# A change to a kernel

A Trainium2 kernel in raw Bass. Each change is traced through the code before it is run; then its result is given, and at the end why.

## The inputs

From the reference program:

~~~python
kernel_name = 'mk_metaformer_d1_conv_nchw384_r4_7182b7'
~~~

The reference program's inputs, by name, type and shape:

~~~text
x: float32 [32, 96, 56, 56]
L0_conv_Wf: float32 [384, 96]
L0_conv_bf: float32 [384]
L0_conv_Wv: float32 [384, 96]
L0_conv_bv: float32 [384]
L0_conv_Wp: float32 [96, 384]
L0_conv_bp: float32 [96]
L0_conv_sim_alpha: float32 [1]
L0_conv_sim_beta: float32 [1]
L0_ffn_W1: float32 [384, 96]
L0_ffn_b1: float32 [384]
L0_ffn_W2: float32 [96, 384]
L0_ffn_b2: float32 [96]
~~~

## The kernel

This version passes the check below. Parts that the changes do not touch are left out, as marked.

~~~python
import numpy as np
import concourse.bass as bass
from concourse import mybir
from contextlib import ExitStack
IMAGES, C, SIDE = 32, 96, 56
PIX = SIDE * SIDE
QS = SIDE // 2
QN = QS * QS
HEADS, HD, CENTERS = 8, 48, 16
D = HEADS * HD
HM = HEADS * CENTERS
ROWS_T = 4
T = QS // ROWS_T
TN = ROWS_T * QS
PW = QS // 4
AREA = PW * PW
HALF = PIX // 2
TA = 4
NA, NB = TA * TN, (T - TA) * TN
GROUPS, GSIZE = 5, IMAGES // 5
GQ = GSIZE * 4
XB = 4
BODY = 2 * XB
BODIES = GQ // BODY
F = 4 * C
FC = F // 128
G1, G2 = F // GROUPS, C // GROUPS
HT = QN // 2
BTILES = 6
EPS_C, EPS_T, EPS_Q, QB = 1e-6, 1e-5, 1e-5, 128.0
QCLIP = float(np.float32(QB - EPS_Q))
NORM_FLOOR = 1e-24
LOADS = 14
POOL_SETS = 7
DVE_SUMS, DVE_SIGNS, DVE_ALL = 4, 20, 24
CONSTS = {}
def shape_constants():
    parts = {"ident": np.eye(128), "ones": np.ones((128, 128))}
    j, m = np.meshgrid(np.arange(HM), np.arange(HM), indexing="ij")
    same = j // CENTERS == m // CENTERS
    parts["first"] = np.where(same & (j < m), 1.0, 0.0) - np.eye(HM)
    p = np.arange(128)
# ... lines 43 to 50 left out
SHAPE_CONSTANTS = shape_constants()
def build(nc, x, Wf, bf, Wv, bv, Wp, bp, alpha, beta, W1, b1, W2, b2, consts, out):
    f32, f16, bf16 = mybir.dt.float32, mybir.dt.float16, mybir.dt.bfloat16
    ALU, ACT, AX = mybir.AluOpType, mybir.ActivationFunctionType, mybir.AxisListType
    ctx = ExitStack()
    with ctx:
        def sb(name, shape, dt=f32):
            return ctx.enter_context(nc.sbuf_tensor(name, shape, dt))
        def sem(name):
            return ctx.enter_context(nc.semaphore(name))
        ps = ctx.enter_context(nc.psum_tensor("ps", [128, 8, 512], f32))
        xbuf = sb("xbuf", [C, XB, HALF])
        tok = sb("tok", [C + 2, GQ, 2, QN], f16)
        xnT = sb("xnT", [TN, 4, T, C + 1])
        xn = sb("xn", [C + 1, 2, QN])
        cenx = sb("cenx", [C + 1, 4, CENTERS])
        cbd = sb("cbd", [C, 2, 4, 2, CENTERS])
        csq = sb("csq", [C, 2, HM])
        cn2 = sb("cn2", [HM, 2])
        cinv = sb("cinv", [HM, 2])
        qT = sb("qT", [HM, C + 1])
        Q = sb("Q", [C + 1, 2, HM])
# ... lines 73 to 96 left out
        cst = sb("cst", [128, SHAPE_CONSTANTS.shape[1]])
# ... lines 98 to 101 left out
        wfT = sb("wfT", [C + 1, D])
        V = sb("V", [C + 1, 4, 2, C + 1])
# ... lines 104 to 109 left out
        alphac, betac = sb("alphac", [HM, 1]), sb("betac", [TN, 1])
        def const(name, rows=128):
            at, n = CONSTS[name]
            return cst[0:rows, at:at + n]
        def bank(b, rows, n, at=0):
            return ps[0:rows, b, at:at + n]
        def pair(b, rows, n):
            return ps[0:rows, b:b + 2, :].rearrange("p b n -> p (b n)")[:, 0:n]
        ident, ones = const("ident"), const("ones")
        y32 = tok[:, :, :, :].rearrange("p q s n -> p (q s n)").bitcast(f32).rearrange("p (q n) -> p q n", n=QN)
        gel = turns[:, 0:3 * FC * HT].rearrange("p (s n) -> p s n", s=3)
        parts = turns[:, 3 * FC * HT:].bitcast(f16).rearrange("p (s n) -> p s n", s=5)
        ghi, glo = parts[:, 0:3, :], parts[:, 3:5, :]
        xq = turns[0:C, 3 * FC * HT:3 * FC * HT + 2 * QN].rearrange("p (s n) -> p s n", s=2)
        simT = turns[0:HM, 3 * FC * HT + 2 * QN:3 * FC * HT + 3 * QN]
        fin = turns[0:C, 0:2 * HALF].rearrange("p (s n) -> p s n", s=2)
        room = [0]
        def early(rows, *shape):
            n = int(np.prod(shape))
            a = y32.rearrange("p q n -> p (q n)")[0:rows, room[0]:room[0] + n]
            room[0] += n
            names = "abc"[:len(shape)]
            return a.rearrange(f"p ({' '.join(names)}) -> p {' '.join(names)}", **dict(zip(names, shape)))
# ... lines 133 to 136 left out
        NAMES = """x_side x_T x_stats x_sum x_dif x_half x_d2 x_v x_var x_rstd x_shift x_norm0 x_norm xn_ps0 xn_ps xn_copied0 xn_copied cen_x cen_f cen_bd
            cen_sq q_ps cen_n2 cen_inv q_scaled q_T q_done s_ps n2_done n2_floor n_newton0 n_square0 n_part0 n_factor0 n_newton1
            n_square1 n_part1 n_slope1 n_curve1 n_factor1 n_inverse cos_done sig_done top_done eq_done
            eqT_ps eqT_copied first_ps sim_done simT_ps0 simT_ps simT_copied0 simT_copied u_ps u_done a_ps a_rden a_done o_ps0 o_ps t_done
            t_T t_stats t_sum t_dif t_half t_d2 t_v t_var t_rstd t_shift t_norm0 t_norm n_ps0 n_ps n_hi0 n_hi n_lo0 n_lo y_clip final""".split()
        S = {n: sem("s_" + n) for n in NAMES}
        f_ps, f_sq = sem("f_ps"), sem("f_sq")
        h_ps, h_max = sem("h_ps"), sem("h_max")
        bh_ps, b_gelu, b_high, b_hi, b_mid, b_lo, by_ps, b_y, b_ymax = (
            sem(n) for n in ("bh_ps", "b_gelu", "b_high", "b_hi", "b_mid", "b_lo", "by_ps", "b_y", "b_ymax"))
        x_in = [sem(f"x_in{j}") for j in range(XB)]
        t_out = [sem(f"t_out{j}") for j in range(XB)]
        f_in = [sem(f"f_in{i}") for i in range(2)]
        f_out = [sem(f"f_out{i}") for i in range(2)]
        g_max, g_T, g_row, g_all, g_eps, g_rec, g_scale, g_bound = (sem(n) for n in ("g_max", "g_T", "g_row", "g_all", "g_eps", "g_rec", "g_scale", "g_bound"))
        w_loaded, pe_set, dve_set, pool_set = sem("w_loaded"), sem("pe_set"), sem("dve_set"), sem("pool_set")
        BANKS = ((0, TA, 0, NA, "0"), (TA, T, NA, QN, ""))
        def reached(eng, s, n):
            if n > 0:
                eng.wait_ge(s, n)
        def done(eng, name, q):
            reached(eng, S[name], q + 1)
        X, M, A, R = 4, 3, 2, 0
        FFN, FINAL = "ffn", "final"
        def pipeline(eng, g, part, steps):
            left_out = {"first": FINAL, "middle": None, "last": FFN}[part]
            steps = [s[:3] for s in steps if left_out is None or left_out not in s]
            def slots(js, body, runs):
                for j in js:
                    for phase, lag, step in steps:
                        d = j - lag + phase
                        if runs(j - lag, d):
                            step(d % BODY, g * GQ + body * BODY + d, body * BODY + d, g * BODIES + body + d // BODY)
            if part == "last":
                slots(range(BODY + 1), 0, lambda n, d: n >= 0 and d < BODY)
                return
            slots(range(-X if part == "first" else 0, BODY), 0, lambda n, d: d >= 0 and (n >= 0 or part == "first"))
            for b in range(1, BODIES):
                slots(range(BODY), b, lambda n, d: True)
            slots([BODY], BODIES - 1, lambda n, d: n < BODY)
        def second_pass(eng, g, steps):
            def slots(js, body, runs):
                for j in js:
                    for lag, step in steps:
                        d = j - lag
                        if runs(d):
                            step(d % BTILES, g * (2 * GQ) + body * BTILES + d, body * (BTILES // 2) + d // 2)
            bodies = 2 * GQ // BTILES
            slots(range(BTILES), 0, lambda d: d >= 0)
            for b in range(1, bodies):
                slots(range(BTILES), b, lambda d: True)
            slots(range(BTILES, BTILES + max(lag for lag, _ in steps)), bodies - 1, lambda d: d < BTILES)
        def y_tile(k, place):
            return y32[0:C, bass.ds(place, 1), k % 2 * HT:(k % 2 + 1) * HT].rearrange("c a n -> c (a n)")
        def image_rows(k, lo=0, n=QS):
            v = xbuf[:, k // 2, :].rearrange("c (r w) -> c r w", w=SIDE)
            return v[:, lo:lo + n, k % 2 * QS:(k % 2 + 1) * QS]
        def heads(ap):
            return ap.rearrange("p (h m) -> p h m", m=CENTERS)
        def over_centers(ap):
            return ap.unsqueeze(2).broadcast_to([TN, T * HEADS, CENTERS])
        block = ctx.enter_context(nc.Block())
        @block.sync
        def _(sp):
            per_row = [(cst[:, :], consts), (w1[:, :, :], W1[0:G1 * GROUPS, :].rearrange("(g r) c -> r g c", g=GROUPS)),
                       (w2[:, :, :], W2[0:G2 * GROUPS, :].rearrange("(g r) f -> r g f", g=GROUPS)),
                       (wf[:, :, 0:C], Wf.rearrange("(k r) c -> r k c", k=4)),
# ... lines 204 to 209 left out
                       (b2c[:, :], b2.rearrange("(c a) -> c a", a=1)), (bpc[:, :], bp.rearrange("(c a) -> c a", a=1)),
                       (alphac[:, :], alpha.rearrange("(c a) -> c a", a=1).broadcast_to([HM, 1])),
                       (betac[:, :], beta.rearrange("(c a) -> c a", a=1).broadcast_to([TN, 1]))]
            assert len(per_row) == LOADS
# ... lines 214 to 218 left out
            def half(a, image, j):
                return a[bass.ds(image + j // 2, 1), j % 2, :, :].rearrange("a c n -> c (a n)")
            def load(src, image, j):
                sp.dma_start(xbuf[:, j, :], half(src, image, j)).then_inc(x_in[j], 16)
            def store(image, j):
                sp.dma_start(half(o_half, image, j), xbuf[:, j, :]).then_inc(t_out[j], 16)
            def load_t(image, j):
                sp.dma_start(fin[:, j % 2, :], half(o_half, image, j)).then_inc(f_in[j % 2], 16)
            def store_final(g, b, j):
                done(sp, "final", g * GQ - GQ + b * BODY + (2 * j + 1))
                sp.dma_start(half(o_half, g * GSIZE - GSIZE + b * (XB // 2), j), fin[:, j % 2, :]).then_inc(f_out[j % 2], 16)
            def final_stored(g, b, j):
                sp.wait_ge(f_out[j % 2], ((g * BODIES + b) * 2 + (j // 2 + 1 - 2 * BODIES)) * 16)
# ... lines 232 to 245 left out
            def begin(g):
                reached(sp, by_ps, g * (2 * GQ))
                for j in range(2):
                    load_t(g * GSIZE - GSIZE, j)
            def group(g, part):
                for b in range(BODIES - 1):
                    body(g, b, part, False)
                body(g, BODIES - 1, part, True)
# ... lines 254 to 272 left out
        def _(pool):
# ... lines 274 to 281 left out
            def means(a, at):
                return a[:, :, at:at + 2].rearrange("p t j -> p j t")
            def moments(s, eps):
                def step(k, q, place, use):
                    b = k % 2
                    a, w = st[s][:, b, :, :], mo[s][:, b, :, :]
                    done(pool, s + "_stats", q)
                    done(pool, s + "_norm", q - 2)
                    nc.gpsimd.tensor_tensor(w[:, 0:4:2, :], means(a, 1), means(a, 4), ALU.add).then_inc(S[s + "_sum"], 1)
                    nc.gpsimd.tensor_tensor(w[:, 1, :], a[:, :, 1], a[:, :, 4], ALU.subtract).then_inc(S[s + "_dif"], 1)
                    done(pool, s + "_sum", q)
                    nc.gpsimd.tensor_scalar(w[:, 6, :], w[:, 2, :], 1.0 / C, eps, ALU.mult, ALU.add).then_inc(S[s + "_v"], 1)
                    done(pool, s + "_dif", q)
                    nc.gpsimd.tensor_scalar(w[:, 3:5, :], w[:, 0:2, :], -0.5, 0.0, ALU.mult, ALU.add)\
                        .then_inc(S[s + "_half"], 1)
                    done(pool, s + "_half", q)
                    nc.gpsimd.tensor_tensor(w[:, 5, :], w[:, 4, :], w[:, 4, :], ALU.mult).then_inc(S[s + "_d2"], 1)
                    done(pool, s + "_v", q)
                    done(pool, s + "_d2", q)
                    nc.gpsimd.tensor_tensor(w[:, 7, :], w[:, 5, :], w[:, 6, :], ALU.add).then_inc(S[s + "_var"], 1)
                    done(pool, s + "_var", q)
                    nc.gpsimd.tensor_tensor(w[:, 8, :], w[:, 7, :], halfpow[0:TN, 0:T], ALU.pow).then_inc(S[s + "_rstd"], 1)
                    done(pool, s + "_rstd", q)
                    nc.gpsimd.tensor_tensor(w[:, 9, :], w[:, 3, :], w[:, 8, :], ALU.mult).then_inc(S[s + "_shift"], 1)
                return step
            def center_squares(k, q, place, use):
                b = k % 2
                done(pool, "cen_bd", q)
                done(pool, "q_ps", q - 2)
                v = cbd[:, b, :, :, :].rearrange("c k h m -> c (k h m)")
                nc.gpsimd.tensor_tensor(csq[:, b, :], v, v, ALU.mult).then_inc(S["cen_sq"], 1)
            def norm_guess(k, q, place, use):
                done(pool, "n2_done", q)
                nc.gpsimd.tensor_scalar(n2c[:, :], n2[:, :], NORM_FLOOR, 0.0, ALU.max, ALU.add).then_inc(S["n2_floor"], 1)
                done(pool, "n2_floor", q)
                done(pool, "cos_done", q - 1)
                i32 = mybir.dt.int32
                nc.gpsimd.tensor_scalar(ninv[:, :].bitcast(i32), n2c[:, :].bitcast(i32), -0.5, float(0x5F3759DF),
                                        ALU.mult, ALU.add).then_inc(S["n_newton0"], 1)
            def newton(k, q, place, use):
                done(pool, "n_newton0", q)
                nc.gpsimd.tensor_tensor(ny2[:, :], ninv[:, :], ninv[:, :], ALU.mult).then_inc(S["n_square0"], 1)
                done(pool, "n_square0", q)
                nc.gpsimd.tensor_tensor(nxy[:, :], ny2[:, :], n2c[:, :], ALU.mult).then_inc(S["n_part0"], 1)
                done(pool, "n_part0", q)
                nc.gpsimd.tensor_scalar(nxy[:, :], nxy[:, :], -0.5, 1.5, ALU.mult, ALU.add).then_inc(S["n_factor0"], 1)
                done(pool, "n_factor0", q)
                nc.gpsimd.tensor_tensor(ninv[:, :], ninv[:, :], nxy[:, :], ALU.mult).then_inc(S["n_newton1"], 1)
# ... lines 330 to 342 left out
            def center_norms(k, q, place, use):
                b = k % 2
                done(pool, "cen_n2", q)
                done(pool, "q_done", q - 2)
                nc.gpsimd.tensor_tensor(cinv[:, b:b + 1], cn2[:, b:b + 1], halfpow[0:HM, 0:1], ALU.pow).then_inc(S["cen_inv"], 1)
            def marks(k, q, place, use):
                done(pool, "top_done", q)
                done(pool, "eqT_ps", q - 1)
                nc.gpsimd.tensor_tensor(heads(eq[:, :]), heads(sig[:, k % 2, :]), over_centers(top[:, :]), ALU.subtract)\
                    .then_inc(S["eq_done"], 1)
            def clipped(g, part):
                def step(k, q, place, use):
                    if isinstance(place, int) and place == 0:
                        pool.wait_ge(g_bound, 2 * g)
                    for d in range(3 * place, 3 * place + 3) if part == "last" else (place,):
                        y = y32[0:C, bass.ds(d, 1), :].rearrange("c a n -> c (a n)")
                        nc.gpsimd.tensor_scalar(y, y, bound[0:C, 0:1], bound[0:C, 1:2], ALU.min, ALU.max)\
                            .then_inc(S["y_clip"], 1)
                return step
            def attention(g, part):
                return [(X, 1, moments("x", EPS_C)), (M, 1, norm_guess), (M, 1, newton), (M, 1, cubic),
                         (X, 1, center_squares), (R, 0, clipped(g, part), FINAL), (X, 1, center_norms),
                        (A, 0, marks), (R, 0, moments("t", EPS_T), FFN)]
            def group(g, part):
                pipeline(pool, g, part, attention(g, part))
                def middle_chunk(k, i, place):
                    reached(pool, b_gelu, i + 1)
                    reached(pool, by_ps, i - 2)
                    nc.gpsimd.tensor_copy(ghi[:, k % 3, HT:2 * HT], gel[:, k % 3, HT:2 * HT]).then_inc(b_mid, 1)
                second_pass(pool, g, [(0, middle_chunk)])
            group(0, "first")
# ... lines 374 to 377 left out
        def _(act):
            def normalise(s, b0, part):
                t0, t1, _, _, end = BANKS[part]
                def step(k, q, place, use):
                    if part == 0:
                        done(act, s + "_shift", q)
                        if s == "x":
                            done(act, "u_ps", q - 4)
                        else:
                            done(act, "n_ps", q - 2)
                    m = mo[s][:, k % 2, :, :]
                    for t in range(t0, t1):
                        dst = xnT[:, k % 4, t, 0:C] if s == "x" else nT[:, k % 2, t, 0:C]
                        ins = nc.scalar.activation(dst, bank(b0 + part, TN, C, (t - t0) * C), ACT.Identity,
                                                   bias=m[:, 9, t:t + 1], scale=m[:, 8, t:t + 1])
                    ins.then_inc(S[s + "_norm" + end], 1)
                return step
            def gather(k, q, place, use):
                if k % 2 == 0:
                    act.wait_ge(x_in[k // 2], use * 16 + 16)
                done(act, "x_T", q - 2)
                nc.scalar.copy(xq[:, k % 2, :].rearrange("c (r w) -> c r w", w=QS), image_rows(k))\
                    .then_inc(S["x_side"], 1)
            def copy_x(part):
                _, _, lo, hi, end = BANKS[part]
                def step(k, q, place, use):
                    done(act, "xn_ps" + end, q)
                    if part == 0:
                        done(act, "s_ps", q - 2)
                    nc.scalar.copy(xn[:, k % 2, lo:hi], bank(part, C + 1, hi - lo))\
                        .then_inc(S["xn_copied" + end], 1)
                return step
            def squares(t0, t1):
                def step(k, q, place, use):
                    if t0 == 0:
                        done(act, "n2_done", q - 1)
                    for t in range(t0, t1):
                        reached(act, f_ps, q * T + t + 1)
                        nc.scalar.activation(sq[:, t, :], bank(2 + t % 2, TN, D), ACT.Square).then_inc(f_sq, 1)
                return step
            def sigmoid(k, q, place, use):
                done(act, "cos_done", q)
                done(act, "sim_done", q - 2)
                nc.scalar.activation(sig[:, k % 2, :], cosb[:, :], ACT.Sigmoid, bias=betac[:, :]).then_inc(S["sig_done"], 1)
            def copy_eq(k, q, place, use):
                done(act, "eqT_ps", q)
                done(act, "first_ps", q - 1)
                nc.scalar.activation(eqT[:, :], ps[:, 4, :].bitcast(bf16)[:, 0:QN], ACT.Relu, bias=ones[0:HM, 0:1],
                                     scale=2.0 ** 127).then_inc(S["eqT_copied"], 1)
            def copy_sim(part):
                _, _, lo, hi, end = BANKS[part]
                def step(k, q, place, use):
                    done(act, "simT_ps" + end, q)
                    if part == 0:
                        done(act, "o_ps", q - 1)
                    nc.scalar.copy(simT[:, lo:hi], bank(4 + part, HM, hi - lo)).then_inc(S["simT_copied" + end], 1)
                return step
            def n_high(half, part):
                _, _, lo, hi, end = BANKS[half]
                def step(k, q, place, use):
                    done(act, "n_ps" + end, q)
                    if part != "first" and half == 0:
                        done(act, "final", q - GQ)
                    o = tok[:, bass.ds(place, 1), 0, lo:hi].rearrange("p a n -> p (a n)")
                    nc.scalar.copy(o, bank(6 + half, C + 2, hi - lo)).then_inc(S["n_hi" + end], 1)
                return step
            def attention(part):
                return [(R, 1, normalise("t", 6, 1), FFN), (A, 1, copy_sim(0)), (R, 1, n_high(0, part), FFN),
                        (A, 1, copy_sim(1)), (R, 1, n_high(1, part), FFN), (X, 1, normalise("x", 0, 0)),
                        (X, 1, normalise("x", 0, 1)), (X, 1, copy_x(0)), (X, 1, copy_x(1)),
                        (A, 0, sigmoid), (M, 0, squares(0, 2)), (X, 0, gather), (M, 0, squares(2, 5)),
                        (A, 0, copy_eq), (M, 0, squares(5, 7)), (R, 0, normalise("t", 6, 0), FFN)]
            act.wait_ge(w_loaded, 16 * LOADS)
            def group(g, part):
                pipeline(act, g, part, attention(part))
                if part != "first":
                    for i in range(2):
                        act.wait_ge(f_out[i], g * (16 * GSIZE))
                def gelu(k, i, place):
                    reached(act, bh_ps, i + 1)
                    reached(act, b_lo, i - 2)
                    h = 3 - 3 * (k % 2)
                    nc.scalar.activation(gel[:, k % 3, :].rearrange("p (c n) -> p c n", c=FC), ps[:, h:h + 3, 0:HT],
                                         ACT.Gelu, scale=scale[:, 0:1]).then_inc(b_gelu, 1)
                    reached(act, by_ps, i - 2)
                    nc.scalar.activation(ghi[:, k % 3, 2 * HT:], ps[:, h + 2, 0:HT], ACT.Gelu, scale=scale[:, 0:1])\
                        .then_inc(b_high, 1)
                def y_out(k, i, place):
                    if isinstance(place, int) and place == GQ - 2 and k % 2 == 1:
                        nc.scalar.activation(ahead[:, :], ones[:, 0:1], ACT.Sigmoid)
                    reached(act, by_ps, i + 1)
                    nc.scalar.activation(y_tile(k, place), bank(6 + k % 2, C, HT), ACT.Identity, bias=b2c[:, :])\
                        .then_inc(b_y, 1)
                nc.scalar.activation(ahead[:, :], ones[:, 0:1], ACT.Gelu)
                act.wait_ge(g_scale, 2 * g + 1)
                second_pass(act, g, [(0, gelu), (3, y_out)])
            group(0, "first")
            for g in range(1, GROUPS):
                group(g, "middle")
            pipeline(act, GROUPS, "last", attention("last"))
        @block.vector
        def _(dve):
            count = [0]
            def step(ins):
                count[0] += 1
                ins.then_inc(dve_set, 1)
                dve.wait_ge(dve_set, count[0])
            v = nc.vector
            dve.wait_ge(w_loaded, 16 * LOADS)
            dve.wait_ge(pool_set, POOL_SETS)
            step(v.tensor_copy(ident16[:, :], ident))
            step(v.tensor_copy(first16[:, :], const("first")))
            for w, gt, total, mean, n in ((w1, gt1, wsum1, wmean1, G1 * C), (w2, gt2, wsum2, wmean2, G2 * F)):
                step(v.reduce_sum(total[:, :], w[:, :, :], AX.X))
            assert count[0] == DVE_SUMS
            dve.wait_ge(pe_set, 1)
            step(v.tensor_scalar(wmean1[:, :], bank(0, G1, GROUPS), 1.0 / (G1 * C), None, ALU.mult))
            step(v.tensor_scalar(wmean2[:, :], bank(1, G2, GROUPS), 1.0 / (G2 * F), None, ALU.mult))
            for w, gt, mean, rows, n in ((w1, gt1, wmean1, G1, C), (w2, gt2, wmean2, G2, F)):
                m = mean[:, :].unsqueeze(2).broadcast_to([rows, GROUPS, n])
                step(v.tensor_tensor(gt[:, :, :], w[:, :, :], m, ALU.is_gt))
                step(v.tensor_tensor(w[:, :, :], w[:, :, :], m, ALU.is_lt))
                step(v.tensor_tensor(w[:, :, :], gt[:, :, :], w[:, :, :], ALU.subtract))
            step(v.tensor_copy(wfT[:, :], bank(2, C + 1, D)))
            wpT = bank(3, C, D).rearrange("r (k o) -> r k o", k=4)
            for h in range(2):
                step(v.tensor_scalar(wph[:, :, h, :], wpT, const("head_of_row", C)[:, h:h + 1], None, ALU.mult))
            step(v.tensor_copy(V[:, :, :, C:C + 1].rearrange("c k h o -> c k (h o)"),
                               const("last_row", C + 1).unsqueeze(1).broadcast_to([C + 1, 4, 2])))
            r, m = slice(C, C + 2), const("bias_part")
            step(v.tensor_copy(b1h[r, :], b1s[r, :]))
            step(v.tensor_tensor(b1l[r, :], b1s[r, :], b1h[r, :], ALU.subtract))
            step(v.tensor_scalar(b1l[r, :], b1l[r, :], m[r, 1:2], None, ALU.mult))
            step(v.scalar_tensor_tensor(w1T[r, :], b1h[r, :], m[r, 0:1], b1l[r, :], ALU.mult, ALU.add))
            assert count[0] == DVE_SIGNS
# ... lines 513 to 517 left out
            step(v.tensor_copy(w2T[:, :, 0:G2 * GROUPS],
                               bank(7, 128, FC * C).rearrange("f (c o) -> f c o", c=FC)[:, :, 0:G2 * GROUPS]))
            assert count[0] == DVE_ALL
            def second_scale(g):
                largest_of_row(2 * g, 1)
                group_scale(2 * g, 1)
            def stats(s, b0, g=0):
                def step(k, q, place, use):
                    if s == "t" and place == 0 and g > 0:
                        second_scale(g)
                    done(dve, s + "_T", q)
                    done(dve, s + "_rstd", q - 2)
                    for t in range(T):
                        src = bank(b0, TN, C, t * C) if t < TA else bank(b0 + 1, TN, C, (t - TA) * C)
                        last_one = v.bn_stats(st[s][:, k % 2, t, :], src)
                    last_one.then_inc(S[s + "_stats"], 1)
                return step
            def pooled(k, q, place, use):
                done(dve, "xn_copied", q)
                done(dve, "u_done", q - 4)
                blocks = xn[:, k % 2, :].rearrange("c (a r b w) -> c a b r w", a=4, r=PW, b=4)
                v.tensor_reduce(cenx[:, k % 4, :].rearrange("c (a b) -> c a b", a=4), blocks, AX.XY, ALU.add)\
                    .then_inc(S["cen_x"], 1)
            def centers(k, q, place, use):
                done(dve, "cen_f", q)
                done(dve, "q_ps", q - 2)
                f = bank(0, C, 4 * CENTERS).rearrange("r (k m) -> r k m", k=4)
                mask = const("head_of_row", C)
                v.tensor_tensor(cbd[:, k % 2, :, :, :], f.unsqueeze(2).broadcast_to([C, 4, 2, CENTERS]),
                                mask.unsqueeze(1).unsqueeze(3).broadcast_to([C, 4, 2, CENTERS]), ALU.mult)\
                    .then_inc(S["cen_bd"], 1)
            def center_floor(k, q, place, use):
                done(dve, "q_ps", q)
                done(dve, "cen_inv", q - 2)
                v.tensor_scalar(cn2[:, k % 2:k % 2 + 1], bank(0, HM, 1, 64), NORM_FLOOR * AREA * AREA, None, ALU.max)\
                    .then_inc(S["cen_n2"], 1)
            def q_scaled(k, q, place, use):
                done(dve, "cen_inv", q)
                v.tensor_scalar(qT[:, :], bank(0, HM, C + 1, 128), cinv[:, k % 2:k % 2 + 1], alphac[:, :],
                                ALU.mult, ALU.mult).then_inc(S["q_scaled"], 1)
            def q_placed(k, q, place, use):
                done(dve, "q_T", q)
                done(dve, "s_ps", q - 2)
                v.tensor_copy(Q[:, k % 2, :], bank(0, C + 1, HM, 256)).then_inc(S["q_done"], 1)
            def norms(t0, t1):
                def step(k, q, place, use):
                    reached(dve, f_sq, q * T + t1)
                    if t0 == 0:
                        done(dve, "n2_floor", q - 1)
                    ins = v.reduce_sum(n2[:, t0 * HEADS:t1 * HEADS],
                                       sq[:, t0:t1, :].rearrange("p t (h d) -> p (t h) d", d=HD), AX.X)
                    if t1 == T:
                        ins.then_inc(S["n2_done"], 1)
                return step
            def cosine(k, q, place, use):
                done(dve, "s_ps", q)
                done(dve, "n_inverse", q)
                done(dve, "sig_done", q - 1)
                v.tensor_tensor(heads(cosb[:, :]), heads(pair(2, TN, T * HM)), over_centers(ninv[:, :]), ALU.mult)\
                    .then_inc(S["cos_done"], 1)
            def maxima(k, q, place, use):
                done(dve, "sig_done", q)
                v.tensor_reduce(top[:, :], heads(sig[:, k % 2, :]), AX.X, ALU.max).then_inc(S["top_done"], 1)
            def masked(k, q, place, use):
                done(dve, "first_ps", q)
                done(dve, "u_ps", q - 2)
                v.scalar_tensor_tensor(sim[:, k % 2, :], pair(4, TN, T * HM), -1.0, sig[:, k % 2, :],
                                       ALU.is_equal, ALU.mult).then_inc(S["sim_done"], 1)
            def summed(k, q, place, use):
                done(dve, "u_ps", q)
                done(dve, "a_ps", q - 1)
                sums = cenx[:, k % 4, :].unsqueeze(1).broadcast_to([C + 1, HEADS, CENTERS])
                v.scalar_tensor_tensor(uT[:, :, 0, :], sums, 1.0 / AREA, heads(bank(4, C + 1, HM)), ALU.mult, ALU.add)\
                    .then_inc(S["u_done"], 1)
            def denominators(k, q, place, use):
                done(dve, "a_ps", q)
                v.reciprocal(rden[:, :], bank(5, HM, 1, C)).then_inc(S["a_rden"], 1)
            def shares(k, q, place, use):
                done(dve, "a_rden", q)
                done(dve, "o_ps", q - 1)
                v.tensor_scalar(aggp[:, :], bank(5, HM, C), rden[:, :], None, ALU.mult).then_inc(S["a_done"], 1)
            def residual(half):
                _, _, lo, hi, end = BANKS[half]
                def step(k, q, place, use):
                    done(dve, "o_ps" + end, q)
                    o = bank(4 + half, C, hi - lo).rearrange("c (r w) -> c r w", w=QS)
                    t = image_rows(k, lo // QS, (hi - lo) // QS)
                    ins = v.scalar_tensor_tensor(t, o, bpc[:, :], t, ALU.add, ALU.add)
                    if half == 1:
                        ins.then_inc(S["t_done"], 1)
                return step
            def n_low(half):
                _, _, lo, hi, end = BANKS[half]
                def step(k, q, place, use):
                    done(dve, "n_hi" + end, q)
                    high, low = (tok[:, bass.ds(place, 1), i, lo:hi].rearrange("p a n -> p (a n)") for i in range(2))
                    v.tensor_tensor(low, bank(6 + half, C + 2, hi - lo), high, ALU.subtract).then_inc(S["n_lo" + end], 1)
                return step
            def h_largest(u0, u1):
                def step(k, q, place, use):
                    for u in range(u0, u1):
                        reached(dve, h_ps, q * (2 * FC) + u + 1)
                        o = hmax[:, bass.ds(place * (2 * FC) + u, 1)]
                        v.tensor_reduce(o, bank(6 + u % 2, 128, HT), AX.X, ALU.max, apply_absolute_value=True)\
                            .then_inc(h_max, 1)
                    if u1 == 2 * FC and place == GQ - 1:
                        reached(dve, h_max, (q + 1) * (2 * FC))
                        largest(hmax[:, :], 0, 128)
                return step
            def largest(src, i, rows):
                v.tensor_reduce(gam[0:rows, i, 0:1], src, AX.X, ALU.max).then_inc(g_max, 1)
            def largest_of_row(n, i):
                dve.wait_ge(g_T, n)
                v.tensor_reduce(gam[0:1, i, 1:2], bank(7, 1, 128), AX.X, ALU.max).then_inc(g_row, 1)
            def group_scale(n, i):
                dve.wait_ge(g_all, n)
                v.tensor_scalar(den[:, i, 0:1], bank(7, 128, 1, 128), EPS_Q, None, ALU.add).then_inc(g_eps, 1)
                dve.wait_ge(g_eps, n)
                v.reciprocal(den[:, i, 1:2], den[:, i, 0:1]).then_inc(g_rec, 1)
                dve.wait_ge(g_rec, n)
                v.tensor_scalar(scale[:, i:i + 1], den[:, i, 1:2], QB, None, ALU.mult).then_inc(g_scale, 1)
                if i == 1:
                    v.tensor_scalar(bound[:, 0:1], den[:, i, 0:1], QCLIP / QB, None, ALU.mult).then_inc(g_bound, 1)
                    v.tensor_scalar(bound[:, 1:2], den[:, i, 0:1], -QCLIP / QB, None, ALU.mult).then_inc(g_bound, 1)
            def y_of(place):
                return y32[0:C, bass.ds(place, 1), :].rearrange("c a n -> c (a n)")
            def finish(part):
                def one(k, q, place, use):
                    if k % 2 == 0:
                        dve.wait_ge(f_in[k // 2 % 2], use * 32 + (k // 4 + 1 - 2 * BODIES) * 16)
                    done(dve, "y_clip", q - GQ)
                    t = fin[:, k // 2 % 2, k % 2 * QN:(k % 2 + 1) * QN]
                    v.scalar_tensor_tensor(t, y_of(place), scale[0:C, 1:2], t, ALU.mult, ALU.add).then_inc(S["final"], 1)
                def step(k, q, place, use):
                    for d in range(3 * place, 3 * place + 3):
                        one(d % BODY, GROUPS * GQ + d, d, GROUPS * BODIES + d // BODY)
                return step if part == "last" else one
            def attention(g, part):
                return [(M, 1, norms(TA, T)), (R, 1, n_low(0), FFN), (R, 1, n_low(1), FFN), (A, 1, summed),
                         (R, 1, h_largest(0, 2), FFN), (A, 1, denominators), (A, 1, shares),
                         (R, 1, h_largest(2, 3), FFN), (R, 1, h_largest(3, 5), FFN),
                         (X, 1, pooled), (M, 1, cosine), (X, 1, centers), (A, 1, residual(0)),
                         (R, 1, h_largest(5, 6), FFN), (A, 1, residual(1)), (X, 1, center_floor),
                         (A, 0, maxima), (X, 1, q_scaled), (R, 0, stats("t", 6, g), FFN),
                         (X, 1, q_placed), (M, 0, norms(0, TA)),
                         (X, 0, stats("x", 0)), (A, 0, masked), (R, 0, finish(part), FINAL)]
            def group(g, part):
                pipeline(dve, g, part, attention(g, part))
                largest_of_row(2 * g + 1, 0)
                group_scale(2 * g + 1, 0)
                def first_chunk(k, i, place):
                    reached(dve, b_gelu, i + 1)
                    reached(dve, by_ps, i - 2)
                    v.tensor_copy(ghi[:, k % 3, 0:HT], gel[:, k % 3, 0:HT]).then_inc(b_hi, 1)
                def low_parts(k, i, place):
                    for high in (b_hi, b_mid, b_high):
                        reached(dve, high, i + 1)
                    reached(dve, by_ps, i - 1)
                    v.scalar_tensor_tensor(glo[:, k % 2, :], gel[:, k % 3, :], QCLIP, ghi[:, k % 3, :],
                                           ALU.min, ALU.subtract).then_inc(b_lo, 1)
                def y_largest(k, i, place):
                    reached(dve, b_y, i + 1)
                    v.tensor_reduce(ymax[:, bass.ds(2 * place + k % 2, 1)], y_tile(k, place), AX.X, ALU.max,
                                    apply_absolute_value=True).then_inc(b_ymax, 1)
                second_pass(dve, g, [(0, first_chunk), (4, y_largest), (1, low_parts)])
                reached(dve, b_ymax, g * (2 * GQ) + 2 * GQ)
                largest(ymax[:, :], 1, C)
            group(0, "first")
            for g in range(1, GROUPS):
                group(g, "middle")
            second_scale(GROUPS)
            pipeline(dve, GROUPS, "last", attention(GROUPS, "last"))
        @block.tensor
        def _(pe):
            mm, tr = nc.tensor.matmul, nc.tensor.transpose
            pe.wait_ge(w_loaded, 16 * LOADS)
            pe.wait_ge(dve_set, DVE_SUMS)
            mm(bank(0, G1, GROUPS), ones[0:G1, 0:G1], wsum1[:, :], start=True, stop=True)
            mm(bank(1, G2, GROUPS), ones[0:G2, 0:G2], wsum2[:, :], start=True, stop=True)
            for k in range(4):
                tr(bank(2, C + 1, C, k * C), wf[:, k, :], ident[0:C, 0:C])
                ins = tr(bank(3, C, C, k * C), wp[:, k * C:(k + 1) * C], ident[0:C, 0:C])
            ins.then_inc(pe_set, 1)
            pe.wait_ge(dve_set, DVE_SIGNS)
            for k in range(4):
                mm(bank(4 + k // 2, C + 1, 2 * C, k % 2 * 2 * C), wv[:, k, :],
                   wph[:, k, :, :].rearrange("r h o -> r (h o)"), start=True, stop=True)
            for g in range(GROUPS):
                tr(bank(6, C, G1, g * G1), w1[:, g, :], ident[0:G1, 0:G1])
                for c in range(FC):
                    ins = tr(bank(7, 128, G2, c * C + g * G2), w2[:, g, c * 128:(c + 1) * 128], ident[0:G2, 0:G2])
            ins.then_inc(pe_set, 1)
            pe.wait_ge(dve_set, DVE_ALL)
            def tile_bank(b0, rows, n, t):
                return bank(b0, rows, n, t * n) if t < TA else bank(b0 + 1, rows, n, (t - TA) * n)
            def to_tokens(s, b0, g=0):
                def step(k, q, place, use):
                    if s == "x":
                        done(pe, "x_side", q)
                        done(pe, "q_done", q - 1)
                    else:
                        done(pe, "t_done", q + 1 - k % 2)
                        reached(pe, h_max, q * (2 * FC))
                        if place == 0 and g > 0:
                            second_largest(g)
                            pe.wait_ge(g_eps, 2 * g)
                    for t in range(T):
                        if s == "x":
                            src = xq[:, k % 2, t * TN:(t + 1) * TN]
                        else:
                            src = xbuf[:, k // 2, k % 2 * QN + t * TN:k % 2 * QN + (t + 1) * TN]
                        ins = tr(tile_bank(b0, TN, C, t), src, ident[0:C, 0:C])
                    ins.then_inc(S[s + "_T"], 1)
                return step
            def x_back(part):
                t0, t1, _, _, end = BANKS[part]
                def step(k, q, place, use):
                    done(pe, "x_norm" + end, q)
                    for t in range(t0, t1):
                        ins = tr(bank(part, C + 1, TN, (t - t0) * TN), xnT[:, k % 4, t, :], ident[0:TN, 0:TN])
                    ins.then_inc(S["xn_ps" + end], 1)
                return step
            def centers(k, q, place, use):
                done(pe, "cen_x", q)
                done(pe, "xn_copied", q)
                for c in range(4):
                    ins = mm(bank(0, C, CENTERS, c * CENTERS), wfT[:, c * C:(c + 1) * C], cenx[:, k % 4, :],
                             start=True, stop=True)
                ins.then_inc(S["cen_f"], 1)
            def center_products(k, q, place, use):
                done(pe, "cen_bd", q)
                done(pe, "cen_sq", q)
                mm(bank(0, HM, 1, 64), csq[:, k % 2, :], ones[0:C, 0:1], start=True, stop=True)
                n = 2 * CENTERS
                for c in range(4):
                    ins = mm(ps[c * n:(c + 1) * n, 0, 128:128 + C + 1],
                             cbd[:, k % 2, c, :, :].rearrange("r h m -> r (h m)"), wf[:, c, :], start=True, stop=True)
                ins.then_inc(S["q_ps"], 1)
            def q_back(k, q, place, use):
                done(pe, "q_scaled", q)
                tr(bank(0, C + 1, HM, 256), qT[:, :], ident).then_inc(S["q_T"], 1)
            def features(t0, t1):
                def step(k, q, place, use):
                    if t0 == 0:
                        done(pe, "cos_done", q - 1)
                    for t in range(t0, t1):
                        if t in (0, TA):
                            done(pe, "xn_copied0" if t == 0 else "xn_copied", q)
                        if t >= 2:
                            reached(pe, f_sq, q * T + t - 1)
                        mm(bank(2 + t % 2, TN, D), xn[:, k % 2, t * TN:(t + 1) * TN], wfT[:, :], start=True, stop=True)\
                            .then_inc(f_ps, 1)
                return step
            def scores(k, q, place, use):
                reached(pe, f_sq, q * T + T)
                done(pe, "q_done", q)
                for t in range(T):
                    ins = mm(tile_bank(2, TN, HM, t), xn[:, k % 2, t * TN:(t + 1) * TN], Q[:, k % 2, :],
                             start=True, stop=True)
                ins.then_inc(S["s_ps"], 1)
            def marks_back(k, q, place, use):
                done(pe, "eq_done", q)
                done(pe, "t_done", q - 1)
                o = ps[:, 4, :].bitcast(bf16)
                for t in range(T):
                    ins = tr(o[:, t * TN:(t + 1) * TN], eq[:, t * HM:(t + 1) * HM], ident16[0:TN, 0:TN])
                ins.then_inc(S["eqT_ps"], 1)
            def find_first(k, q, place, use):
                done(pe, "eqT_copied", q)
                for t in range(T):
                    ins = mm(tile_bank(4, TN, HM, t), eqT[:, t * TN:(t + 1) * TN], first16[:, :], start=True, stop=True)
                ins.then_inc(S["first_ps"], 1)
            def sim_back(part):
                t0, t1, _, _, end = BANKS[part]
                def step(k, q, place, use):
                    done(pe, "sim_done", q)
                    for t in range(t0, t1):
                        ins = tr(tile_bank(4, HM, TN, t), sim[:, k % 2, t * HM:(t + 1) * HM], ident[0:TN, 0:TN])
                    ins.then_inc(S["simT_ps" + end], 1)
                return step
            def aggregate(k, q, place, use):
                done(pe, "simT_copied0", q)
                for t in range(T):
                    ins = mm(bank(4, C + 1, HM), xnT[:, k % 4, t, :], sim[:, k % 2, t * HM:(t + 1) * HM],
                             start=t == 0, stop=t == T - 1)
                ins.then_inc(S["u_ps"], 1)
            def project(k, q, place, use):
                done(pe, "u_done", q)
                done(pe, "simT_copied", q)
                n, turned = 2 * CENTERS, uT[:, :, :, :].rearrange("c h s m -> c (h s m)")
                for h in range(2):
                    for c in range(4):
                        ins = mm(ps[c * n:(c + 1) * n, 5, 0:C + 1], turned[:, (2 * c + h) * n - h * CENTERS:(2 * c + h + 1) * n - h * CENTERS],
                                 V[:, c, h, :], start=h == 0, stop=h == 1)
                ins.then_inc(S["a_ps"], 1)
            def spread(part):
                _, _, lo, hi, end = BANKS[part]
                def step(k, q, place, use):
                    done(pe, "a_done", q)
                    mm(bank(4 + part, C, hi - lo), aggp[:, :], simT[:, lo:hi], start=True, stop=True)\
                        .then_inc(S["o_ps" + end], 1)
                return step
            def t_back(part):
                t0, t1, _, _, end = BANKS[part]
                def step(k, q, place, use):
                    done(pe, "t_norm" + end, q)
                    for t in range(t0, t1):
                        ins = tr(tile_bank(6, C + 2, TN, t), nT[:, k % 2, t, :], ident[0:TN, 0:TN])
                    ins.then_inc(S["n_ps" + end], 1)
                return step
            def hidden(dst, place, s, c):
                for part in range(2):
                    ins = mm(dst, w1T[:, c * 128:(c + 1) * 128],
                             tok[:, bass.ds(place, 1), part, s * HT:(s + 1) * HT].rearrange("p a n -> p (a n)"),
                             start=part == 0, stop=part == 1)
                return ins
            def hidden_tiles(u0, u1):
                def step(k, q, place, use):
                    for u in range(u0, u1):
                        if u < 2:
                            done(pe, "n_lo0" if u == 0 else "n_lo", q)
                        if u >= 2:
                            reached(pe, h_max, q * (2 * FC) + u - 1)
                        hidden(bank(6 + u % 2, 128, HT), place, u // FC, u % FC).then_inc(h_ps, 1)
                return step
            def attention(g):
                return [(M, 1, scores), (A, 1, sim_back(0)), (R, 1, t_back(0), FFN), (A, 1, sim_back(1)),
                        (R, 1, t_back(1), FFN), (A, 1, aggregate), (R, 1, hidden_tiles(0, 2), FFN), (A, 1, project),
                        (X, 1, x_back(0)), (R, 1, hidden_tiles(2, 4), FFN), (X, 1, x_back(1)),
                        (R, 1, hidden_tiles(4, 5), FFN), (A, 1, spread(0)), (R, 1, hidden_tiles(5, 6), FFN),
                        (X, 1, centers), (A, 1, spread(1)), (M, 0, features(0, 1)), (X, 1, center_products),
                        (M, 0, features(1, 2)), (R, 0, to_tokens("t", 6, g), FFN), (M, 0, features(2, 4)),
                        (X, 1, q_back), (M, 0, features(4, 6)), (A, 0, marks_back), (X, 0, to_tokens("x", 0)),
                        (M, 0, features(6, 7)), (A, 0, find_first)]
            def column_to_row(n, i):
                pe.wait_ge(g_max, n)
                tr(bank(7, 1, 128), gam[:, i, 0:1], ident).then_inc(g_T, 1)
            def row_to_column(n, i):
                pe.wait_ge(g_row, n)
                mm(bank(7, 128, 1, 128), ones[0:1, 0:128], gam[0:1, i, 1:2], start=True, stop=True).then_inc(g_all, 1)
            def second_largest(g):
                reached(pe, b_y, g * (2 * GQ))
                column_to_row(2 * g, 1)
                row_to_column(2 * g, 1)
            def group(g, part):
                pipeline(pe, g, part, attention(g))
                def up(k, i, place):
                    reached(pe, b_high, i - 1)
                    for c in range(FC):
                        ins = hidden(bank(3 - 3 * (k % 2) + c, 128, HT), place, k % 2, c)
                    ins.then_inc(bh_ps, 1)
                    if place == 0 and k == 0:
                        row_to_column(2 * g + 1, 0)
                        done(pe, "q_done", g * GQ + (GQ - 1 + X))
                def down(k, i, place):
                    reached(pe, b_lo, i + 1)
                    reached(pe, b_y, i - 1)
                    for n, (part, s, c) in enumerate((part, s, c) for part, s in ((ghi, k % 3), (glo, k % 2))
                                                     for c in range(FC)):
                        ins = mm(bank(6 + k % 2, C, HT), w2T[:, c, :], part[:, s, c * HT:(c + 1) * HT],
                                 start=n == 0, stop=n == 2 * FC - 1)
                    ins.then_inc(by_ps, 1)
                reached(pe, h_max, g * (GQ * 2 * FC) + GQ * 2 * FC)
                column_to_row(2 * g + 1, 0)
                done(pe, "cos_done", g * GQ + (GQ - 1 + M))
                done(pe, "t_done", g * GQ + (GQ - 1 + A))
                second_pass(pe, g, [(0, up), (3, down)])
                reached(pe, b_high, g * (2 * GQ) + 2 * GQ)
            group(0, "first")
            for g in range(1, GROUPS):
                group(g, "middle")
            second_largest(GROUPS)
            pipeline(pe, GROUPS, "last", attention(GROUPS))
INPUTS = ["x"] + ["L0_conv_" + n for n in ("Wf", "bf", "Wv", "bv", "Wp", "bp", "sim_alpha", "sim_beta")] \
    + ["L0_ffn_" + n for n in ("W1", "b1", "W2", "b2")]
def kernel(**inputs):
    import concourse.bacc as bacc
    from concourse.bass_utils import run_bass_kernel_spmd
    nc = bacc.Bacc("TRN2", target_bir_lowering=False, num_devices=1)
    arrays = {f"in_{n}": np.ascontiguousarray(inputs[n]) for n in INPUTS}
    arrays["in_constants"] = SHAPE_CONSTANTS
    args = [nc.dram_tensor(n, a.shape, mybir.dt.from_np(a.dtype), kind="ExternalInput").ap() for n, a in arrays.items()]
    args.append(nc.dram_tensor("out_0", (IMAGES, C, SIDE, SIDE), mybir.dt.float32, kind="ExternalOutput").ap())
    build(nc, *args)
    r = run_bass_kernel_spmd(nc, [arrays], core_ids=[0])
    return r.results[0]["out_0"]
~~~

## The check

Each version is built for the chip and then run in the instruction-level simulator with its race detector on. The run must end, and the outputs must be finite and agree with the reference within bounds. A version can fail by a data race, a semaphore race, a deadlock, NaN or inf, wrong values, a read of memory that it has not written, or a refusal by the build. The simulator fills memory that was never written with NaN and refuses most reads of bytes that still belong to an earlier tile.

## Change 1, to the kernel above

~~~diff
--- before.py
+++ after.py
@@ -15,6 +15,7 @@
 PW = QS // 4
 AREA = PW * PW
 HALF = PIX // 2
+SPARE = 384
 TA = 4
 NA, NB = TA * TN, (T - TA) * TN
 GROUPS, GSIZE = 5, IMAGES // 5
@@ -456,7 +457,7 @@
                 def gelu(k, i, place):
                     reached(act, bh_ps, i + 1)
                     reached(act, b_lo, i - 2)
-                    h = 3 - 3 * (k % 2)
+                    h = 3 * (k % 2)
                     nc.scalar.activation(gel[:, k % 3, :].rearrange("p (c n) -> p c n", c=FC), ps[:, h:h + 3, 0:HT],
                                          ACT.Gelu, scale=scale[:, 0:1]).then_inc(b_gelu, 1)
                     reached(act, by_ps, i - 2)
@@ -541,7 +542,7 @@
             def centers(k, q, place, use):
                 done(dve, "cen_f", q)
                 done(dve, "q_ps", q - 2)
-                f = bank(0, C, 4 * CENTERS).rearrange("r (k m) -> r k m", k=4)
+                f = bank(1, C, 4 * CENTERS, SPARE).rearrange("r (k m) -> r k m", k=4)
                 mask = const("head_of_row", C)
                 v.tensor_tensor(cbd[:, k % 2, :, :, :], f.unsqueeze(2).broadcast_to([C, 4, 2, CENTERS]),
                                 mask.unsqueeze(1).unsqueeze(3).broadcast_to([C, 4, 2, CENTERS]), ALU.mult)\
@@ -549,16 +550,16 @@
             def center_floor(k, q, place, use):
                 done(dve, "q_ps", q)
                 done(dve, "cen_inv", q - 2)
-                v.tensor_scalar(cn2[:, k % 2:k % 2 + 1], bank(0, HM, 1, 64), NORM_FLOOR * AREA * AREA, None, ALU.max)\
+                v.tensor_scalar(cn2[:, k % 2:k % 2 + 1], bank(1, HM, 1, SPARE + 64), NORM_FLOOR * AREA * AREA, None, ALU.max)\
                     .then_inc(S["cen_n2"], 1)
             def q_scaled(k, q, place, use):
                 done(dve, "cen_inv", q)
-                v.tensor_scalar(qT[:, :], bank(0, HM, C + 1, 128), cinv[:, k % 2:k % 2 + 1], alphac[:, :],
+                v.tensor_scalar(qT[:, :], bank(5, HM, C + 1, SPARE), cinv[:, k % 2:k % 2 + 1], alphac[:, :],
                                 ALU.mult, ALU.mult).then_inc(S["q_scaled"], 1)
             def q_placed(k, q, place, use):
                 done(dve, "q_T", q)
                 done(dve, "s_ps", q - 2)
-                v.tensor_copy(Q[:, k % 2, :], bank(0, C + 1, HM, 256)).then_inc(S["q_done"], 1)
+                v.tensor_copy(Q[:, k % 2, :], bank(3, C + 1, HM, SPARE)).then_inc(S["q_done"], 1)
             def norms(t0, t1):
                 def step(k, q, place, use):
                     reached(dve, f_sq, q * T + t1)
@@ -714,7 +715,7 @@
                 def step(k, q, place, use):
                     if s == "x":
                         done(pe, "x_side", q)
-                        done(pe, "q_done", q - 1)
+                        done(pe, "xn_copied", q - 1)
                     else:
                         done(pe, "t_done", q + 1 - k % 2)
                         reached(pe, h_max, q * (2 * FC))
@@ -741,21 +742,21 @@
                 done(pe, "cen_x", q)
                 done(pe, "xn_copied", q)
                 for c in range(4):
-                    ins = mm(bank(0, C, CENTERS, c * CENTERS), wfT[:, c * C:(c + 1) * C], cenx[:, k % 4, :],
+                    ins = mm(bank(1, C, CENTERS, SPARE + c * CENTERS), wfT[:, c * C:(c + 1) * C], cenx[:, k % 4, :],
                              start=True, stop=True)
                 ins.then_inc(S["cen_f"], 1)
             def center_products(k, q, place, use):
                 done(pe, "cen_bd", q)
                 done(pe, "cen_sq", q)
-                mm(bank(0, HM, 1, 64), csq[:, k % 2, :], ones[0:C, 0:1], start=True, stop=True)
+                mm(bank(1, HM, 1, SPARE + 64), csq[:, k % 2, :], ones[0:C, 0:1], start=True, stop=True)
                 n = 2 * CENTERS
                 for c in range(4):
-                    ins = mm(ps[c * n:(c + 1) * n, 0, 128:128 + C + 1],
+                    ins = mm(ps[c * n:(c + 1) * n, 5, SPARE:SPARE + C + 1],
                              cbd[:, k % 2, c, :, :].rearrange("r h m -> r (h m)"), wf[:, c, :], start=True, stop=True)
                 ins.then_inc(S["q_ps"], 1)
             def q_back(k, q, place, use):
                 done(pe, "q_scaled", q)
-                tr(bank(0, C + 1, HM, 256), qT[:, :], ident).then_inc(S["q_T"], 1)
+                tr(bank(3, C + 1, HM, SPARE), qT[:, :], ident).then_inc(S["q_T"], 1)
             def features(t0, t1):
                 def step(k, q, place, use):
                     if t0 == 0:
@@ -864,11 +865,12 @@
                 def up(k, i, place):
                     reached(pe, b_high, i - 1)
                     for c in range(FC):
-                        ins = hidden(bank(3 - 3 * (k % 2) + c, 128, HT), place, k % 2, c)
+                        ins = hidden(bank(3 * (k % 2) + c, 128, HT), place, k % 2, c)
                     ins.then_inc(bh_ps, 1)
                     if place == 0 and k == 0:
                         row_to_column(2 * g + 1, 0)
                         done(pe, "q_done", g * GQ + (GQ - 1 + X))
+                        done(pe, "t_done", g * GQ + (GQ - 1 + A))
                 def down(k, i, place):
                     reached(pe, b_lo, i + 1)
                     reached(pe, b_y, i - 1)
@@ -879,8 +881,8 @@
                     ins.then_inc(by_ps, 1)
                 reached(pe, h_max, g * (GQ * 2 * FC) + GQ * 2 * FC)
                 column_to_row(2 * g + 1, 0)
+                done(pe, "cen_n2", g * GQ + (GQ - 1 + X))
                 done(pe, "cos_done", g * GQ + (GQ - 1 + M))
-                done(pe, "t_done", g * GQ + (GQ - 1 + A))
                 second_pass(pe, g, [(0, up), (3, down)])
                 reached(pe, b_high, g * (2 * GQ) + 2 * GQ)
             group(0, "first")
~~~

### Trace

1. The hunks in order:
 - `SPARE = 384`: a new column offset.
 - ACT `gelu`: `h` becomes 0 for even k and 3 for odd k.
 - DVE `centers`: reads bank 1 columns 384..447.
 - DVE `center_floor`: reads bank 1 column 448.
 - DVE `q_scaled`: reads bank 5 columns 384..480.
 - DVE `q_placed`: reads bank 3 columns 384..511.
 - PE `to_tokens("x")`: waits `xn_copied` q-1 instead of `q_done` q-1.
 - PE `centers`, `center_products`, `q_back`: write the same new places.
 - PE `up`: banks 0-2 for even k, 3-5 for odd; gains the `t_done` wait at place 0, k 0.
 - PE `group`: a `cen_n2` wait replaces the earlier `t_done` wait.

2. Do the new columns fit, and are their bytes free?
 - Bank 1 holds x tokens in 3*96 = 288 columns and `x_back` in NB = 336. Columns 384..448 are outside both.
 - Bank 5 holds `find_first` in 384 columns, `sim_back` and `spread` in 336, `project` in 97. Columns 384..480 are outside.
 - Bank 3 holds features in D = 384 columns and scores in 3*128 = 384. Columns 384..511 end at 512 exactly.
 - Every PE write stays within one bank. Every reader moved to the column of its writer (`cen_f` 384, norm 448, q 384, q_T 384), so nothing unwritten is read.

3. Do the new `start=True` writes destroy an open accumulation? `first_mm` clears the bits of a whole bank over the written quadrants. `project` accumulates in bank 5 over h, but its eight matmuls are issued in one step, and `center_products` comes in another. Features, scores and centers are single matmuls. No group is open in banks 1, 3 or 5 when a new write comes.

4. Is the weaker `to_tokens("x")` wait enough? In one slot PE issues `centers`, `center_products` and `q_back` for image d-1 before `to_tokens("x")` for d. `q_back` waits `q_scaled`, which waits `cen_inv`, which waits `cen_n2`, so `center_floor` has left bank 1. `xn_copied` frees the columns of banks 0 and 1. This place closes at `done(pe, "q_scaled", q)`.

5. The second pass. `up` with k = 0 writes banks 0, 1, 2, columns 0..391, overlapping the center columns 384..391 of bank 1. The `cen_n2` wait for image GQ-1+X covers the last read there; `cos_done` covers bank 2. Before k = 1 writes banks 3-5, the waits `q_done` and `t_done` follow in program order. `gelu` reads the same bank triples. `up` of tile i waits `b_high` at i-1, so tile i-2 has been read. Do these waits hang? `cen_n2`, `q_done` and `t_done` all come from DVE pipeline steps ahead of `largest_of_row`, whose partners on PE lie in the pipeline or are issued already. No cycle appears.

6. Bank 3 during the pipeline. In the first group at j = -3, M lag 0 gives image -3+3 = 0, and X lag 1 gives -3-1+4 = 0, so `features` and `q_back` of image 0 share a slot. PE order: `features(2, 4)`, `q_back`, `features(4, 6)`.
 - Feature t = 3 writes bank 2+3%2 = 3 and raises `f_ps` to 4.
 - ACT `squares(2, 5)` then reads `bank(2 + t % 2, TN, D)`, bank 3, partitions 0..111, and raises `f_sq` to 4 when done.
 - `q_back` waits only `q_scaled` and writes bank 3, partitions 0..96, columns 384..511.

7. Does anything order that ACT read and that PE write? `q_scaled` depends on `cen_inv` and on DVE work for image 0's centers, none of which follows the square of t = 3. The next PE wait on `f_sq` for t = 3 is in `features(4, 6)` at t = 5 (`reached(pe, f_sq, q * T + t - 1)`, value 4), after `q_back`. In the other direction, ACT waits only `f_ps` = 4, satisfied before `q_back`. Nothing orders them. The columns differ, but the Trainium skill's PSUM page says that two different engines in one bank and 32-partition quadrant collide even at disjoint columns, with wrong data and an error; it requires ordering by bank and quadrant.

8. The reader of that transpose. DVE `q_placed` reads bank 3 columns 384..511 after `q_T`. PE goes on to `features(4, 6)` with t = 5 into bank 3, waiting `f_sq` = 4 but not `q_done`. A PE write and a DVE read in bank 3 are again unordered. ACT's read of t = 3 or t = 5 may also meet the DVE read. `scores` does wait `q_done`, but comes in a later slot. Before the change, bank 0 carried all of this, with waits between each pair.

9. Bank 5. At j = -1, `spread(1)` runs for image 0 and `center_products` for image 2. PE issues `spread(1)` into bank 5 and then `center_products` into partitions 0..127 of bank 5, waiting `cen_bd` and `cen_sq`. DVE order is `centers`, `residual(0)`, `residual(1)`, so `cen_bd` is raised before `residual(1)` reads bank 5. `t_done` is not waited on in `center_products`. A second unordered pair stands, DVE read against PE write, in shared quadrants. `q_scaled` itself is safe against the later `find_first`, since `q_back` waits for it.

10. Is bank sharing tolerated elsewhere, making this harmless? `residual(0)` reads bank 4 while `spread(1)` writes bank 5; `copy_x(0)` has bank 0 while `x_back(1)` has bank 1; `hidden_tiles` alternates 6 and 7 against `h_max`. Those overlaps sit in different banks; the pairs of steps 7 to 9 do not.

11. Left-out lines (`body`, `cubic`, constants) set none of these orders: the waits of the steps in question are printed. Bytes, shapes, accumulation and second-pass waits hold. The fault met first is expected in bank 3 at j = -3, where PE's `q_back` and ACT's square of t = 3 have no order; bank 5 follows at j = -1. The forecast is a PSUM bank conflict reported as a data race; the remaining doubt is whether disjoint columns of one bank count in the check.

Verdict before the run: it fails with a data race (chance of passing: 14 in 100).

### Result

The version failed with a data race.

~~~text
PsumBankConflict: PSUM bank conflict (core 0): Activation READ(ps) and the earlier PE WRITE(ps) both use PSUM bank 3, partitions 0-31, and nothing orders them: the earlier instruction is PE instruction #62 and engine Activation is only synchronized with PE instructions through #61.
Prior Instruction I-31007 :  PE Matmult wait:S[s_q_scaled]>=1 out=[dt.float32@ps_set+1920:[[4096, 97], [1, 128]]] in=[dt.float32@cst_set:[[390, 128], [1, 128]], dt.float32@qT_set:[[97, 128], [1, 97]]] start_tensor_calc=True stop_tensor_calc=True is_transpose=True tile_size=(128, 128) tile_position=(0, 0)  update:S[s_q_T]++1
Current Instruction I-10062 : ACT Activation wait:S[f_ps]>=4 out=[dt.float32@sq_set+1152:[[2688, 112], [1, 384]]] in=[dt.float32@ps_set+1536:[[4096, 112], [1, 384]], 0, 1, 0] func=ActivationFunctionType.Square  update:S[f_sq]++1
~~~

## Trying a fix

Steps 6 and 7 found this: PE's `q_back` writes bank 3 (`s_q_T`), ACT's square for `f_ps` 4 reads it, unordered. Steps 8 and 9 fall too: q moves to bank 1 after `cen_bd`; q_T moves to bank 5, where `find_first` must wait for `q_done`.

~~~diff
--- before.py
+++ after.py
@@ -555,10 +555,10 @@
             def q_scaled(k, q, place, use):
                 done(dve, "cen_inv", q)
-                v.tensor_scalar(qT[:, :], bank(5, HM, C + 1, SPARE), cinv[:, k % 2:k % 2 + 1], alphac[:, :],
+                v.tensor_scalar(qT[:, :], bank(1, HM, C + 1, 128), cinv[:, k % 2:k % 2 + 1], alphac[:, :],
                                 ALU.mult, ALU.mult).then_inc(S["q_scaled"], 1)
             def q_placed(k, q, place, use):
                 done(dve, "q_T", q)
                 done(dve, "s_ps", q - 2)
-                v.tensor_copy(Q[:, k % 2, :], bank(3, C + 1, HM, SPARE)).then_inc(S["q_done"], 1)
+                v.tensor_copy(Q[:, k % 2, :], bank(5, C + 1, HM, SPARE)).then_inc(S["q_done"], 1)
             def norms(t0, t1):
                 def step(k, q, place, use):
@@ -752,10 +752,10 @@
                 n = 2 * CENTERS
                 for c in range(4):
-                    ins = mm(ps[c * n:(c + 1) * n, 5, SPARE:SPARE + C + 1],
+                    ins = mm(ps[c * n:(c + 1) * n, 1, 128:128 + C + 1],
                              cbd[:, k % 2, c, :, :].rearrange("r h m -> r (h m)"), wf[:, c, :], start=True, stop=True)
                 ins.then_inc(S["q_ps"], 1)
             def q_back(k, q, place, use):
                 done(pe, "q_scaled", q)
-                tr(bank(3, C + 1, HM, SPARE), qT[:, :], ident).then_inc(S["q_T"], 1)
+                tr(bank(5, C + 1, HM, SPARE), qT[:, :], ident).then_inc(S["q_T"], 1)
             def features(t0, t1):
                 def step(k, q, place, use):
@@ -786,4 +786,5 @@
             def find_first(k, q, place, use):
                 done(pe, "eqT_copied", q)
+                done(pe, "q_done", min(q + 1, IMAGES * 4 - 1))
                 for t in range(T):
                     ins = mm(tile_bank(4, TN, HM, t), eqT[:, t * TN:(t + 1) * TN], first16[:, :], start=True, stop=True)
~~~

Bank 1 is free after `xn_copied`, and `q_back` waits for `q_scaled` before `to_tokens` reuses it. In DVE order `q_scaled` follows `residual(1)`, so bank 5 is free for q_T; `find_first` then waits for `q_placed` of the next image. The clamp at 127 avoids a wait for an image that never comes. The risk is a further unordered pair at a group boundary or in the second pass, which looks small. Chance of passing: 85 in 100.

The patched version passed the check.

The run confirms that the patched version has no unordered bank pair and ends; it was not run on a chip. The patch cures the fault: q and q_T stand in banks whose users wait for each other. It gives up q's place in bank 5, and `find_first` can no longer overlap the next image's `q_placed`. Keeping q_T in bank 3 with a wait in `q_back` for the same image's square of t = 3 would hang at the end of the first group: `q_back` of image 27 is issued at j = 8 of that group, while `features` of image 27 comes only in the next one. No hunk was tested alone.

## Why change 1 failed

The deciding rule, no two engines in one PSUM bank and quadrant without order, is in the message and on the Trainium skill's PSUM page. On the chip the run can end in that page's collision error and with wrong data when the two accesses overlap in time. Before the change bank 0 held the center results: `xn_copied`, `cen_bd`, `q_scaled` and the `q_done` wait of `to_tokens` ordered its users, and features and squares never use it.

The trace in hindsight. Steps 6 and 7 decided it, and they hold. The result settles step 11's doubt: disjoint columns of one bank do count in the check.

The pair with `q_placed` in step 8 and the `residual(1)` pair in step 9 were not reported, so not run to a verdict. The traced lines support both, and the patched version has neither: q lies in bank 1, and q_T lies in bank 5 behind `q_scaled`, with `find_first` waiting for its read.

To carry over. When a PSUM result moves into spare columns of another bank, list every access to that bank that can overlap in time, in the same slot, in neighbouring slots and in the second pass. Find an order for each pair of accesses by different engines that share a 32-partition quadrant. Disjoint columns do not separate them, while different quadrants do.
